# A change to a kernel

A Trainium2 kernel in raw Bass. Each change is traced through the code before it is run; then its result is given, and at the end why.

## The inputs

From the reference program:

~~~python
kernel_name = 'mk_decoder_postln_d1_seqx_r8_991e30'
~~~

The reference program's inputs, by name, type and shape:

~~~text
x: float32 [64, 128, 128]
ctx_768: float32 [64, 77, 96]
mask_BxS2_bf1: bool [64, 77]
L0_attn_W_qkv: float32 [128, 384]
L0_attn_b_qkv: float32 [384]
L0_attn_W_proj: float32 [128, 128]
L0_attn_b_proj: float32 [128]
L0_xattn_Wq: float32 [128, 128]
L0_xattn_Wk: float32 [96, 128]
L0_xattn_Wv: float32 [96, 128]
L0_xattn_Wo: float32 [128, 128]
L0_ffn_phi_w: float32 [2048, 128]
L0_ffn_phi_b: float32 [2048]
L0_ffn_expert_w: float32 [64, 128, 128]
L0_ffn_expert_b: float32 [64, 128]
~~~

## The kernel

This version passes the check below. Parts that the changes do not touch are left out, as marked.

~~~python
from contextlib import ExitStack
import numpy as np
import concourse.bass as bass
from concourse import mybir
ALU = mybir.AluOpType
ACT = mybir.ActivationFunctionType
X = mybir.AxisListType.X
F32 = mybir.dt.float32
F32R = mybir.dt.float32r
F16 = mybir.dt.float16
BF16 = mybir.dt.bfloat16
U8 = mybir.dt.uint8
B, S, D = 64, 128, 128
TOKENS = B * S
# ... lines 15 to 17 left out
EXPERTS, SLOTS = 64, 32
NP = EXPERTS * SLOTS
MADE = SLOTS // 2
# ... lines 21 to 32 left out
def reach(eng, sem, value):
    if not isinstance(value, int) or value > 0:
        eng.wait_ge(sem, value)
class Store:
    def __init__(self, nc, ctx, stage):
        self.nc, self.ctx, self.stage = nc, ctx, stage
    def sb(self, name, shape, dt=F32):
        return self.ctx.enter_context(self.nc.sbuf_tensor(f"{self.stage}_{name}", shape, dt))
    def ps(self, name, shape, dt=F32):
        return self.ctx.enter_context(self.nc.psum_tensor(f"{self.stage}_{name}", shape, dt))
    def sem(self, name):
        return self.ctx.enter_context(self.nc.semaphore(f"{self.stage}_{name}"))
def setup(nc, io, w):
    with ExitStack() as ctx:
        st = Store(nc, ctx, "setup")
# ... lines 48 to 56 left out
        loaded, cross_loaded, rep, folded, evac = (
            st.sem(n) for n in ("loaded", "cross_loaded", "rep", "folded", "evac"))
        block = ctx.enter_context(nc.Block())
# ... lines 60 to 63 left out
        def _(sync):
            for dst, src in loads:
                sync.dma_start(dst[:], src).then_inc(loaded, 16)
            sync.dma_start(w.mask[:], io["mask"]).then_inc(w.mask_loaded, 16)
        @block.scalar
        def _(act):
            for dst, src in cross_loads:
                act.dma_start(dst[:], src).then_inc(cross_loaded, 16)
            act.wait_ge(rep, 1)
            act.activation(warm[:], ones[:, 0:1], ACT.Exp)
        @block.vector
        def _(dve):
            dve.memset(ones[:], 1.0).then_inc(rep, 1)
            dve.memset(w.neg_half[:], -0.5)
            dve.memset(w.eps[:], EPS)
            dve.wait_ge(loaded, 16 * len(loads))
            dve.wait_ge(rep, 1)
            for n, c in enumerate((0, 2)):
                dve.tensor_scalar(brep[:, n, :], ones[:], bqkv[:, c:c + 1], None, ALU.mult).then_inc(rep, 1)
            dve.tensor_copy(w.ident16[:], w.ident)
            dve.tensor_scalar(w.neg_ident[:], w.ident, -1.0, None, ALU.mult)
            dve.wait_ge(cross_loaded, 16 * len(cross_loads))
            dve.tensor_scalar(w.xqs[:], w.xq[:], SCALE, None, ALU.mult)
            dve.wait_ge(folded, 1)
            dve.tensor_copy(w.m[:], pa[:, 0:128])
            dve.tensor_copy(w.w2a[:, 0:128], pa[:, 128:256])
            dve.tensor_copy(w.cvec[:], pb[:, 0:1])
            dve.tensor_copy(w.w2a[:, 128:129], pb[:, 1:2])
            dve.tensor_copy(w.beta[:], pb[:, 2:3])
            dve.tensor_copy(w.b2[:], pb[:, 128:256]).then_inc(evac, 1)
        @block.gpsimd
        def _(pool):
            pool.memset(w.xh[96:128].bitcast(F32), 1.0)
        @block.tensor
        def _(pe):
            pe.wait_ge(loaded, 16 * len(loads))
            pe.wait_ge(rep, 3)
            pe.matmul(pa[:, 0:128], wT[:, 0, :], wT[:, 1, :], start=True, stop=True)
            pe.matmul(pa[:, 128:256], wT[:, 2, :], wproj[:], start=True, stop=True)
            pe.matmul(pb[:, 0:1], wT[:, 1, :], bqkv[:, 0:1], start=True, stop=True)
            pe.matmul(pb[:, 1:2], wT[:, 0, :], bqkv[:, 1:2], start=True, stop=True)
            pe.matmul(pb[:, 2:3], brep[:, 0, :], bqkv[:, 1:2], start=True, stop=True)
            pe.matmul(pb[:, 128:256], brep[:, 1, :], wproj[:], start=True, stop=False)
            pe.matmul(pb[:, 128:256], ones[0:1, :], bproj[:], start=False, stop=True).then_inc(folded, 1)
def attention(nc, io, w):
    GB = 4
    GROUPS = B // GB
    x_in = io["x"].rearrange("(q b s) d -> q s b d", q=4, s=S)
    with ExitStack() as ctx:
        st = Store(nc, ctx, "attn")
# ... lines 114 to 120 left out
        mx = st.sb("mx", [128, GB])
        nb = [st.sb(f"nb{i}", [128, GB]) for i in range(2)]
        pr = [st.sb(f"pr{i}", [128, 512]) for i in range(2)]
        sums = [st.sb(f"sums{i}", [128, GB]) for i in range(2)]
        pT = [st.sb(f"pT{i}", [128, 512]) for i in range(2)]
        rinv = st.sb("rinv", [128, GB])
# ... lines 127 to 131 left out
        shift = [st.sb(f"shift{i}", [128, GB]) for i in range(2)]
        psU, psS, psT, psX = (st.ps(n, [128, 512]) for n in ("U", "S", "T", "X"))
# ... lines 134 to 148 left out
        block = ctx.enter_context(nc.Block())
# ... lines 150 to 155 left out
        def _(pool):
            for q in range(4):
                pool.dma_start(w.xres[:, q * 2048:(q + 1) * 2048].rearrange("s (b d) -> s b d", d=D), x_in[q])\
                    .then_inc(x_loaded[q], 16)
            pool.memset(w.xl[96:128].bitcast(F32), 0.0).then_inc(row_set, 1)
            pool.wait_ge(row_set, 1)
            for i in range(2):
                pool.tensor_copy(w.pack[i][:, :, 0:256], w.fill_row.unsqueeze(2).to_broadcast([128, 4, 256]))
                pool.memset(w.pack[i][:, :, 256:WIDE].bitcast(F32), 0.0).then_inc(w.pack_set, 1)
            for k in STEPS:
                for g in groups(k, 1):
                    pool.wait_ge(band_done, 3 * g + 1)
                    pool.tensor_tensor(band[4][:], band[1][:], band[2][:], ALU.add).then_inc(low_ready, 1)
                for g in groups(k, 3):
                    pool.wait_ge(mv_ready, g + 1)
                    pool.tensor_tensor(veps[:], mv[g % 2][:, :, 1], w.eps[:, 0:GB], ALU.add).then_inc(pool_chain, 1)
                    pool.wait_ge(pool_chain, g + 1)
                    reach(pool, x1_ready, g - 1)
                    pool.tensor_tensor(rstd[g % 2][:], veps[:], w.neg_half[:, 0:GB], ALU.pow).then_inc(rstd_ready, 1)
        @block.sync
        def _(sync):
            for g in range(GROUPS):
                reach(sync, s_made, g - 1)
                sync.dma_start(xTg[g % 2][:], io["xT"][:, residual(g)]).then_inc(xT_loaded[g % 2], 16)
                if g == 1:
                    sync.wait_ge(fill_made, 1)
                    sync.dma_start(w.fill_by_batch, w.fills[:]).then_inc(w.fill_stored, 16)
            for r in range(3):
                sync.dma_start(w.cg[r][:], io["ctxT"][:, r * 2 * JP:(r + 1) * 2 * JP]).then_inc(w.c_loaded[r], 16)
            sync.wait_ge(w.pack_set, 2)
            sync.wait_ge(w.fill_stored, 16)
            for r in FIRST:
                sync.wait_ge(w.low_ready, r + 1)
                store_and_pack(sync, w, r)
        @block.tensor
        def _(pe):
# ... lines 192 to 239 left out
        def _(act):
# ... lines 241 to 280 left out
        def _(dve):
# ... lines 282 to 284 left out
            for k in STEPS:
# ... lines 286 to 338 left out
                for g in groups(k, 3):
                    dve.wait_ge(rstd_ready, g + 1)
                    reach(dve, x1_ready, g - 1)
                    dve.scalar_tensor_tensor(out=shift[g % 2][:], in0=mv[g % 2][:, :, 0], scalar=-1.0,
                                             in1=rstd[g % 2][:], op0=ALU.mult, op1=ALU.mult).then_inc(shift_ready, 1)
                for g in groups(k, 1):
                    dve.wait_ge(mx_done, g + 1)
                    dve.tensor_scalar(nb[g % 2][:], mx[:], -0.5, None, ALU.mult).then_inc(f_ready, 1)
                for r in [k - GROUPS] if k - GROUPS in FIRST else []:
                    dve.wait_ge(w.high_ready, r + 1)
                    dve.tensor_tensor(w.qk[:, 1, :], psU[:, 0:WIDE], w.qk[:, 0, :], ALU.subtract).then_inc(w.low_ready, 1)
def store_and_pack(sync, w, r):
# ... lines 351 to 357 left out
    high, low = (w.halves[r % 2, i].rearrange("(e q) c -> e q c", q=4) for i in range(2))
# ... lines 359 to 361 left out
def attend_context(nc, io, w):
# ... lines 363 to 365 left out
    with ExitStack() as ctx:
        st = Store(nc, ctx, "cross")
# ... lines 368 to 372 left out
        mx = [st.sb(f"mx{i}", [128, 128], F32R) for i in range(2)]
# ... lines 374 to 391 left out
        qk_made, high_ready, low_ready, t_made = w.qk_made, w.high_ready, w.low_ready, w.t_made
        kd_ready, v_made, vd_ready = (st.sem(n) for n in ("kd_ready", "v_made", "vd_ready"))
        s_made, mx_ready, m_made, mT_ready, e_ready, av_made, rs_ready, oT_ready = (
            st.sem(n) for n in ("s_made", "mx_ready", "m_made", "mT_ready", "e_ready", "av_made", "rs_ready",
                                "oT_ready"))
        pj_made, y_done, st_done, mv_ready, ve_done, rstd_ready, x2_kept, xT_made, xh_ready, xl_ready = (
            st.sem(n) for n in ("pj_made", "y_done", "st_done", "mv_ready", "ve_done", "rstd_ready",
                                "x2_kept", "xT_made", "xh_ready", "xl_ready"))
        diff_done, w_made, wh_done = (st.sem(n) for n in ("diff_done", "w_made", "wh_done"))
        consts_set, vd_clear, od_set, pT_set = (st.sem(n) for n in ("consts_set", "vd_clear", "od_set", "pT_set"))
        block = ctx.enter_context(nc.Block())
# ... lines 403 to 415 left out
        def _(sync):
            def load_context(r):
                sync.wait_ge(v_made, r - 2)
                sync.dma_start(cg[r % 3][:], io["ctxT"][:, r * 2 * JP:(r + 1) * 2 * JP]).then_inc(c_loaded[r % 3], 16)
            for r in range(2, PAIRS):
                if r + 1 < PAIRS:
                    load_context(r + 1)
                if r == 4:
                    sync.dma_start(w.phi[:], io["phi"].rearrange("(c r) d -> r c d", r=128)).then_inc(w.phi_loaded, 16)
                    sync.dma_start(w.bias[:], io["phi_b"]).then_inc(w.phi_loaded, 16)
                sync.wait_ge(low_ready, r + 1)
                store_and_pack(sync, w, r)
        @block.tensor
        def _(pe):
            held = []
            def take_bank(reader, count):
                for sem, value in held:
                    pe.wait_ge(sem, value)
# ... lines 434 to 445 left out
            def turn_max(n):
                pe.wait_ge(mx_ready, 2 * n + 2)
                take_bank(mT_ready, n + 1)
                pe.matmul(psM[:, 0:128], mx[n % 2][:], w.neg_ident[:], start=True, stop=True).then_inc(m_made, 1)
# ... lines 450 to 453 left out
            def turn_x2(n):
                pe.wait_ge(x2_kept, n + 1)
                take_bank(xl_ready, n + 1)
                pe.transpose(psM[:, 0:128], w.xres[:, tokens(n)], w.ident).then_inc(xT_made, 1)
            def scores(n, half):
# ... lines 459 to 461 left out
                pe.wait_ge(kd_ready, 2 * n + half + 1)
# ... lines 463 to 476 left out
            def shift(n):
                pe.wait_ge(mT_ready, n + 1)
                for q in range(4):
                    for i in range(4):
                        gr = slice(32 * i, 32 * i + 32)
                        ins = pe.matmul(psP[:, i, q, :], pick[gr, q, 0:J], mT[gr, :], start=False, stop=True,
                                        skip_group_check=True)
                ins.then_inc(t_made, 1)
            def values(n, part):
                if part == 0:
                    pe.wait_ge(vd_ready, n // 2 + 1)
                    pe.wait_ge(e_ready, n + 1)
# ... lines 489 to 493 left out
            def sums(n, part):
# ... lines 495 to 500 left out
            def turn_weights(c):
                pe.wait_ge(diff_done, c + 1)
                pe.wait_ge(e_ready, B)
# ... lines 504 to 543 left out
        def _(act):
            def exponentials(n, half):
                if half == 0:
                    act.wait_ge(t_made, n + 1)
                    reach(act, av_made, n - 1)
                hs = slice(2 * half, 2 * half + 2)
                ins = act.activation(pT[n % 2][0:J, hs, :, :], psP[:, hs, :, :], ACT.Exp)
                if half == 1:
                    ins.then_inc(e_ready, 1)
            def weights_high(c):
                b = slice(c * 512, (c + 1) * 512)
                act.wait_ge(w_made, c + 1)
                act.copy(w.w1h[:, b], psW[:, b]).then_inc(wh_done, 1)
            for n in STEPS:
# ... lines 558 to 567 left out
                for r in projected(n):
                    act.wait_ge(qk_made, r + 1)
                    reach(act, stored, 16 * r)
                    act.copy(qk[:, 0, :], psM[:, 0:WIDE]).then_inc(high_ready, 1)
# ... lines 572 to 583 left out
                if is_batch(n - 4):
                    act.wait_ge(xT_made, n - 3)
                    act.copy(w.xh[0:127, tokens(n - 4)], psM[0:127, 0:128]).then_inc(xh_ready, 1)
        @block.vector
        def _(dve):
            for i in range(2):
                dve.memset(mx[i][:].bitcast(F32), 0.0)
            dve.tensor_copy(pick[:], w.sel.unsqueeze(2).to_broadcast([128, 4, JP])).then_inc(consts_set, 1)
# ... lines 592 to 594 left out
            def split_low(r):
                dve.wait_ge(high_ready, r + 1)
                dve.tensor_tensor(qk[:, 1, :], psM[:, 0:WIDE], qk[:, 0, :], ALU.subtract)\
                    .then_inc(low_ready, 1)
            def peak(n, half):
                dve.wait_ge(s_made, 2 * n + half + 1)
                if half == 0:
                    reach(dve, m_made, n - 1)
                dve.tensor_reduce(mx[n % 2][:].rearrange("t (i q) -> t q i", i=4)[:, 2 * half:2 * half + 2, :],
                                  psS[:, :, 0:HW].rearrange("p q (i t) -> p q i t", i=4), X, ALU.max)\
                    .then_inc(mx_ready, 1)
            def add_residual(n):
                dve.wait_ge(pj_made, n + 1)
                reach(dve, x2_kept, n - 1)
                dve.tensor_tensor(y[n % 2][:], psM[:, 0:128], w.xres[:, tokens(n)], ALU.add).then_inc(y_done, 1)
# ... lines 610 to 615 left out
            def invert_sums(n):
                dve.wait_ge(av_made, n + 1)
                reach(dve, oT_ready, n)
                dve.reciprocal(rs[:], psO[:, 1, :]).then_inc(rs_ready, 1)
# ... lines 620 to 623 left out
            def divide(n):
                dve.wait_ge(rs_ready, n + 1)
                reach(dve, pj_made, n - 1)
                dve.tensor_tensor(oT[n % 2][:], psO[:, 0, :], rs[:], ALU.mult).then_inc(oT_ready, 1)
# ... lines 628 to 670 left out
        def _(pool):
# ... lines 672 to 674 left out
            def set_ones():
                pool.memset(od[:], 0.0).then_inc(od_set, 1)
                pool.wait_ge(od_set, 1)
                pool.memset(blocks(od[0:J].unsqueeze(1)), 1.0).then_inc(od_set, 1)
# ... lines 679 to 688 left out
            def normalise(n):
                pool.wait_ge(mv_ready, n + 1)
                pool.tensor_tensor(veps[:], mv[n % 2][:, 1:2], w.eps[:, 0:1], ALU.add).then_inc(ve_done, 1)
# ... lines 692 to 695 left out
                pool.tensor_scalar(w.xres[:, tokens(n)], y[n % 2][:], mv[n % 2][:, 0:1], rstd[n % 2][:],
                                   ALU.subtract, ALU.mult).then_inc(x2_kept, 1)
# ... lines 698 to 707 left out
def gather_slots(nc, io, w, psX):
    TILES = TOKENS // 128
    UNITS = 2 * TILES
    KEEPS = 3
    with ExitStack() as ctx:
        st = Store(nc, ctx, "gather")
        mx = [st.sb(f"mx{i}", [128, 2, 16], F32R) for i in range(2)]
        e = [st.sb(f"e{i}", [128, 2, 16, 32]) for i in range(2)]
        rsum = [st.sb(f"rsum{i}", [128, 32]) for i in range(2)]
        rinv = [st.sb(f"rinv{i}", [128, 32]) for i in range(2)]
# ... lines 718 to 723 left out
        psL = [st.ps(f"L{i}", [128, 2, 512]) for i in range(2)]
        x2h_ready, x2l_ready = st.sem("x2h_ready"), st.sem("x2l_ready")
        (l_made, low_max, mx_ready, kept, shifted, e_ready, sum_done, rinv_ready, d_ready, d_read, dh_ready, dl_ready,
         x_made) = (
            st.sem(n) for n in ("l_made", "low_max", "mx_ready", "kept", "shifted", "e_ready", "sum_done", "rinv_ready",
                                "d_ready", "d_read", "dh_ready", "dl_ready", "x_made"))
        stored = [st.sem(f"stored{i}") for i in range(KEEPS)]
        block = ctx.enter_context(nc.Block())
# ... lines 732 to 737 left out
        def _(sync):
            sync.dma_start(w.we[:], io["expert_w"].rearrange("n d h -> d n h")).then_inc(w.we_loaded, 16)
            sync.dma_start(w.beT[:], io["expert_bT"]).then_inc(w.be_loaded, 16)
            for u in range(UNITS):
                sync.wait_ge(kept, 2 * u + 2)
                sync.dma_start(w.kept[rows(u), u % 2], keep[u % KEEPS][:]).then_inc(stored[u % KEEPS], 16)
            for i in range(KEEPS):
                sync.wait_ge(stored[i], 16 * len(range(i, UNITS, KEEPS)))
        @block.tensor
        def _(pe):
            for k in ORDER:
                for u in units(k, 0):
# ... lines 750 to 755 left out
                    ins.then_inc(l_made, 1)
                for u in units(k, 1):
                    pe.wait_ge(mx_ready, u + 1)
                    pe.wait_ge(kept, 2 * u + 2)
                    for i in range(2):
                        ins = pe.matmul(psL[u % 2][:, i, :], w.neg_ident[:],
                                        mx[u % 2][:, i, :].unsqueeze(2).to_broadcast([128, 16, 32]), start=False,
                                        stop=True, skip_group_check=True)
                    ins.then_inc(shifted, 1)
                for u in units(k, 4):
                    t, j, first, last = u // 2, u % 2, u < 2, u >= UNITS - 2
                    pe.wait_ge(d_ready, u + 1)
                    pe.matmul(psX[:, 2 * j + 1, :], w.xres[:, rows(u)], dd[u % 4][:, 1, :], start=first, stop=last)\
# ... lines 769 to 771 left out
                    out = psX[:, 2 * j, :]
                    pe.matmul(out, x2h[t % 2][:], dh[j][:], start=first, stop=False)
                    pe.matmul(out, x2h[t % 2][:], dl[j][:], start=False, stop=False)
                    pe.matmul(out, x2l[t % 2][:], dh[j][:], start=False, stop=last).then_inc(x_made, 1)
        @block.scalar
        def _(act):
            def keep_bank(u, i):
                act.copy(keep[u % KEEPS][:, :, 16 * i:16 * i + 16],
                         psL[u % 2][:, i, :].rearrange("t (n p) -> t p n", n=16)[:, MADE:SLOTS, :]).then_inc(kept, 1)
            for k in ORDER:
                for u in units(k, 0):
                    act.wait_ge(l_made, u + 1)
                    reach(act, stored[u % KEEPS], 16 * (u // KEEPS))
                    keep_bank(u, 1)
                for u in units(k, 1):
                    act.wait_ge(shifted, u + 1)
                    reach(act, d_ready, u - 1)
                    act.activation(e[u % 2][:], psL[u % 2][:].rearrange("p i (n s) -> p i n s", n=16), ACT.Exp)\
                        .then_inc(e_ready, 1)
# ... lines 791 to 801 left out
        @block.vector
        def _(dve):
            for k in ORDER:
                for u in units(k, 0):
                    by_expert = psL[u % 2][:].rearrange("p i (n s) -> p i n s", n=16)
                    dve.wait_ge(l_made, u + 1)
                    reach(dve, shifted, u - 1)
                    dve.tensor_reduce(mx[u % 2][:, 0, :], by_expert[:, 0], X, ALU.max).then_inc(low_max, 1)
                    dve.wait_ge(kept, 2 * u + 1)
                    dve.tensor_reduce(mx[u % 2][:, 1, :], by_expert[:, 1], X, ALU.max).then_inc(mx_ready, 1)
                for u in units(k, 1):
                    dve.wait_ge(e_ready, u + 1)
                    reach(dve, rinv_ready, u - 1)
                    dve.tensor_reduce(rsum[u % 2][:].rearrange("p (i n) -> p i n", i=2), e[u % 2][:], X, ALU.add)\
                        .then_inc(sum_done, 1)
                    dve.wait_ge(sum_done, u + 1)
                    reach(dve, d_ready, u - 1)
                    dve.reciprocal(rinv[u % 2][:], rsum[u % 2][:]).then_inc(rinv_ready, 1)
                for u in units(k, 2):
                    t = u // 2
                    if u % 2 == 0:
                        dve.wait_ge(x2h_ready, t + 1)
                        reach(dve, x_made, u - 2)
                        dve.tensor_tensor(x2l[t % 2][:], w.xres[:, rows(u)], x2h[t % 2][:], ALU.subtract)\
                            .then_inc(x2l_ready, 1)
        @block.gpsimd
        def _(pool):
            for k in ORDER:
                for u in units(k, 3):
                    pool.wait_ge(dh_ready, u + 1)
                    reach(pool, x_made, u - 1)
                    pool.tensor_tensor(dl[u % 2][:], dd[u % 4][:, 0, :], dh[u % 2][:], ALU.subtract).then_inc(dl_ready, 1)
                for u in units(k, 1):
                    pool.wait_ge(rinv_ready, u + 1)
                    reach(pool, d_read, u - 3)
                    reach(pool, dl_ready, u - 3)
                    pool.tensor_tensor(
# ... lines 839 to 845 stand in the diff
        stats = st.sb("stats", [128, 16, 6])
        mv = st.sb("mv", [128, 16, 2])
# ... lines 848 to 863 stand in the diff
        def _(dve):
            for c in range(4):
                dve.tensor_scalar(xt[:, c, :], psX[:, c, :], 65000.0, -33000.0, ALU.min, ALU.max).then_inc(xt_ready, 1)
            def statistics(c):
                dve.wait_ge(t_made, c + 1)
                for k in PARTS[c]:
                    ins = dve.bn_stats(stats[:, k, :], psT[:, k, :])
                ins.then_inc(st_done, 1)
                dve.wait_ge(st_done, c + 1)
                dve.memset(w.scratch[:], 0.0)
                for k in PARTS[c]:
                    ins = dve.bn_aggr(mv[:, k, :], stats[:, k, :])
# ... lines 876 to 881 stand in the diff
                ins.then_inc(n_ready, 1)
            for c in range(4):
                statistics(c)
# ... lines 885 to 908 stand in the diff
                pe.wait_ge(zT_ready, c + 1)
                for g in range(16):
                    out = psY[g % 4 * 32:g % 4 * 32 + 32, c, g // 4 * 128:(g // 4 + 1) * 128]
                    ins = pe.matmul(out, zT[:, c, g * 32:(g + 1) * 32], w.we[:, 16 * c + g, :], start=True, stop=True)
                ins.then_inc(y_made, 1)
            def turn_products(c):
                pe.wait_ge(y_ready, c + 1)
                for k in PARTS[c]:
                    ins = pe.transpose(psT[:, k, :], y[:, k, :], w.ident)
                ins.then_inc(yT_made, 1)
            def turn_ordered(c):
                pe.wait_ge(yT_ready, 4)
                for k in PARTS[c]:
                    ins = pe.transpose(psT[:, k, :], yT[:, k * 128:(k + 1) * 128], w.ident)
                ins.then_inc(yk_made, 1)
            for c in range(4):
                pe.wait_ge(xt_ready, c + 1)
# ... lines 926 to 931 stand in the diff
                for k in PARTS[c]:
                    ins = pe.transpose(psT[:, k, :], z[:, k, :], w.ident)
                ins.then_inc(zT_made, 1)
                if c > 0:
# ... lines 936 to 941 stand in the diff
            for c in range(4):
                turn_ordered(c)
        @block.scalar
        def _(act):
            def keep_products(c):
                act.wait_ge(y_made, c + 1)
                act.copy(y[:, 4 * c:4 * c + 4, :], psY[:, c, :].rearrange("s (k h) -> s k h", k=4)).then_inc(y_ready, 1)
            for c in range(4):
                p = slice(4 * c, 4 * c + 4)
                act.wait_ge(n_ready, c + 1)
                act.activation(z[:, p, :], n[:, p, :], ACT.Tanh).then_inc(z_ready, 1)
                act.wait_ge(zT_made, c + 1)
                act.copy(zT[:, c, :], psT[:, p, :].rearrange("d k s -> d (k s)")).then_inc(zT_ready, 1)
# ... lines 955 to 978 stand in the diff
        mv = [st.sb(f"mv{i}", [128, 2]) for i in range(2)]
        veps = st.sb("veps", [128, 1])
# ... lines 981 to 996 stand in the diff
            return [k - lag] if 0 <= k - lag < UNITS else []
        def tiles(k, lag):
            return [(k - lag) // 2] if (k - lag) % 2 == 0 and 0 <= k - lag < UNITS else []
# ... lines 1000 to 1013 stand in the diff
                    sync.dma_start(out[p * 256:(p + 1) * 256, :].rearrange("(b s) d -> s b d", b=2), res[p % 2][:])\
                        .then_inc(stored[p % 2], 16)
            for i in range(2):
                sync.wait_ge(stored[i], 16 * (TILES // 4))
        @block.tensor
# ... lines 1019 to 1036 stand in the diff
                    if u % 2 == 0:
                        reach(pe, y_done, t - 1)
                    for c in range(8):
                        ins = pe.matmul(psY[t % 2][:, 0:128], cT[u % 2][:, c, :], w.yk[:, 8 * (u % 2) + c, :],
                                        start=(u % 2 == 0 and c == 0), stop=(u % 2 == 1 and c == 7))
                    ins.then_inc(cT_read, 1)
                for u in units(k, 2):
# ... lines 1044 to 1050 stand in the diff
            for k in ORDER:
                for u in units(k, 3):
                    act.wait_ge(cT_made, u + 1)
# ... lines 1054 to 1068 stand in the diff
                        act.wait_ge(stored[t // 2 % 2], 16 * (t // 4))
                    act.activation(res[t // 2 % 2][:, t % 2, :], y[t % 2][:], ACT.Identity, bias=shift[t % 2][:],
# ... lines 1071 to 1101 stand in the diff
                    dve.tensor_tensor(y[t % 2][:], psY[t % 2][:, 0:128], w.xres[:, t * 128:(t + 1) * 128], ALU.add)\
                        .then_inc(y_done, 1)
                    dve.wait_ge(y_done, t + 1)
                    dve.bn_stats(stats[:], y[t % 2][:]).then_inc(st_done, 1)
                    dve.wait_ge(st_done, t + 1)
# ... lines 1107 to 1131 stand in the diff
                    pool.wait_ge(ve_done, t + 1)
                    reach(pool, res_ready, t - 1)
                    pool.tensor_tensor(rstd[t % 2][:], veps[:], w.neg_half[:, 0:1], ALU.pow).then_inc(rstd_ready, 1)
                    pool.wait_ge(rstd_ready, t + 1)
                    pool.tensor_scalar(shift[t % 2][:], mv[t % 2][:, 0:1], -1.0, rstd[t % 2][:], ALU.mult, ALU.mult)\
                        .then_inc(shift_ready, 1)
class Weights:
    pass
def decoder_block(nc, io, out):
    with ExitStack() as ctx:
        st = Store(nc, ctx, "kept")
        w = Weights()
        x1T_space = ExitStack()
        w.xres = st.sb("xres", [128, TOKENS])
        w.xh = st.sb("xh", [128, TOKENS], F32R)
        w.xl = st.sb("xl", [128, TOKENS], F32R)
        w.consts = st.sb("consts", [128, C_END])
        w.ident = w.consts[:, C_IDENT:C_ROW]
# ... lines 1150 to 1153 left out
        w.neg_ident = st.sb("neg_ident", [128, 128], F32R)
# ... lines 1155 to 1157 left out
        w.c_loaded = [st.sem(f"c_loaded{i}") for i in range(3)]
        w.mask_loaded, w.fill_stored = st.sem("mask_loaded"), st.sem("fill_stored")
        w.phi_loaded, w.we_loaded, w.be_loaded = (st.sem(n) for n in ("phi_loaded", "we_loaded", "be_loaded"))
        w.phi = st.sb("phi", [128, 16, 128])
        w.bias = st.sb("bias", [128, 16])
        with ExitStack() as first:
            sf = Store(nc, first, "first")
            w.x1T = x1T_space.enter_context(nc.sbuf_tensor("first_x1T", [128, TOKENS], F32, side="right"))
# ... lines 1166 to 1176 left out
            w.halves = nc.dram_tensor("first_halves", (2, 2, 128, wide), F32, kind="Internal").ap()
            w.qk_made, w.high_ready, w.low_ready, w.stored, w.pack_set, w.t_made = (
                sf.sem(n) for n in ("qk_made", "high_ready", "low_ready", "stored", "pack_set", "t_made"))
            w.packed = [sf.sem("packed0"), sf.sem("packed1")]
            setup(nc, io, w)
# ... lines 1182 to 1189 stand in the diff
        w.kept = nc.dram_tensor("kept_logits", (TOKENS, 2, SLOTS - MADE, 32), F32, kind="Internal").ap()
        with ExitStack() as banks:
            sl = Store(nc, banks, "slots")
            psX = sl.ps("X", [128, 4, 512])
# ... lines 1194 to 1201 stand in the diff
    get = lambda name: np.asarray(inputs[name])
    x = get("x").reshape(TOKENS, D)
    context = np.zeros((B, JP, CD), np.float32)
    context[:, :J] = get("ctx_768")
    by_dim = np.arange(D).reshape(4, 32).T.reshape(D)
    host = {
# ... lines 1208 to 1211 left out
        "phi": get("L0_ffn_phi_w"), "phi_b": get("L0_ffn_phi_b").reshape(16, 128).T,
# ... lines 1213 to 1225 left out
~~~

## The check

Each version is built for the chip and then run in the instruction-level simulator with its race detector on. The run must end, and the outputs must be finite and agree with the reference within bounds. A version can fail by a data race, a semaphore race, a deadlock, NaN or inf, wrong values, a read of memory that it has not written, or a refusal by the build. The simulator fills memory that was never written with NaN and refuses most reads of bytes that still belong to an earlier tile. The race detector takes semaphore waits and drains, with what follows from them, as order. Queue order serves between TensorE's matmuls and transposes, except in the row-tile case below; on another engine it does not order a compute instruction's write after an earlier compute instruction's read, whatever the distance. It also counts as data races, when nothing orders them, two engines on one PSUM bank and 32-partition quadrant, reads included; two matmuls from different row tiles of one tiling mode into one bank and quadrant; and two Pool instructions in which different Q7 cores both read or both write the same 16 partitions, the cores being counted from each operand's start partition. A wait on an engine's compute instruction covers its earlier compute instructions. Most reads of SBUF or PSUM bytes last written under another tensor's name are refused, padding included.

## Change 1, to the kernel above

~~~diff
--- before.py
+++ after.py
@@ -839,7 +839,7 @@
                         dd[u % 4][:].rearrange("p i (n s) -> p i n s", n=16), e[u % 2][:],
                         rinv[u % 2][:].rearrange("p (i n) -> p i n", i=2).unsqueeze(3).to_broadcast([128, 2, 16, 32]),
                         ALU.mult).then_inc(d_ready, 1)
-def run_experts(nc, w, psX):
+def run_experts(nc, w, psX, mix):
     with ExitStack() as ctx:
         st = Store(nc, ctx, "expert")
         xt = st.sb("xt", [128, 4, 512])
@@ -848,16 +848,17 @@
         veps = st.sb("veps", [128, 16])
         rstd = st.sb("rstd", [128, 16])
         n = st.sb("n", [128, 16, 128])
-        z = st.sb("z", [128, 16, 128])
+        z = w.phi
         zT = st.sb("zT", [128, 4, 512])
         y = n
         yT = xt[:].rearrange("h c x -> h (c x)")
         psT = st.ps("T", [128, 16, 128])
-        psY = psX
+        psY = psT[:].rearrange("s (c k) h -> s c (k h)", c=4)
         (xt_ready, t_made, st_done, mv_ready, ve_done, rstd_ready, n_ready, z_ready, zT_made, zT_ready, y_made,
          y_ready, yT_made, yT_ready, yk_made) = (
             st.sem(n) for n in ("xt_ready", "t_made", "st_done", "mv_ready", "ve_done", "rstd_ready", "n_ready",
                                 "z_ready", "zT_made", "zT_ready", "y_made", "y_ready", "yT_made", "yT_ready", "yk_made"))
+        w2_ready = st.sem("w2_ready")
         block = ctx.enter_context(nc.Block())
         PARTS = [range(4 * c, 4 * c + 4) for c in range(4)]
         @block.vector
@@ -876,6 +877,7 @@
                 ins.then_inc(mv_ready, 1)
             def normalise(c):
                 dve.wait_ge(rstd_ready, c + 1)
+                dve.wait_ge(w2_ready, 2)
                 for k in PARTS[c]:
                     ins = dve.tensor_scalar(n[:, k, :], psT[:, k, :], mv[:, k, 0:1], rstd[:, k:k + 1],
                                             ALU.subtract, ALU.mult)
@@ -885,24 +887,37 @@
                 if c > 0:
                     normalise(c - 1)
             normalise(3)
+            mix.peaks(dve, 0)
             dve.wait_ge(w.be_loaded, 16)
             for c in range(4):
+                if c == 2:
+                    mix.invert_sums(dve, 0)
+                if c == 3:
+                    mix.invert_sums(dve, 1)
                 dve.wait_ge(yT_made, c + 1)
                 dve.tensor_tensor(yT.rearrange("h (p n) -> h p n", n=EXPERTS)[:, :, 16 * c:16 * c + 16],
                                   psT[:, 4 * c:4 * c + 4, :].rearrange("h k (g p) -> h p (k g)", p=SLOTS),
                                   w.beT[:, 16 * c:16 * c + 16].unsqueeze(1).to_broadcast([128, SLOTS, 16]),
                                   ALU.add).then_inc(yT_ready, 1)
+            mix.peaks(dve, 1)
         @block.gpsimd
         def _(pool):
             for low, high in ((w.w1h, w.w2h), (w.w1l, w.w2l)):
                 pool.tensor_copy(high[:].rearrange("d (p n) -> d n p", n=EXPERTS),
-                                 low[:].rearrange("d (n p) -> d n p", n=EXPERTS)[:, :, 0:MADE])
+                                 low[:].rearrange("d (n p) -> d n p", n=EXPERTS)[:, :, 0:MADE]).then_inc(w2_ready, 1)
             for c in range(4):
                 p = slice(4 * c, 4 * c + 4)
                 pool.wait_ge(mv_ready, c + 1)
                 pool.tensor_tensor(veps[:, p], mv[:, p, 1], w.eps[:, p], ALU.add).then_inc(ve_done, 1)
                 pool.wait_ge(ve_done, c + 1)
                 pool.tensor_tensor(rstd[:, p], veps[:, p], w.neg_half[:, p], ALU.pow).then_inc(rstd_ready, 1)
+            mix.lower(pool, 0)
+            mix.divide(pool, 0)
+            mix.divide(pool, 1)
+        @block.sync
+        def _(sync):
+            mix.load(sync, 0)
+            mix.load(sync, 1)
         @block.tensor
         def _(pe):
             def products(c):
@@ -926,6 +941,10 @@
                 for k in PARTS[c]:
                     ins = pe.transpose(psT[:, k, :], xt[:, c, k % 4 * 128:(k % 4 + 1) * 128], w.ident)
                 ins.then_inc(t_made, 1)
+            pe.wait_ge(xt_ready, 4)
+            pe.wait_ge(w2_ready, 2)
+            mix.logits(pe, 0)
+            mix.logits(pe, 1)
             pe.wait_ge(w.we_loaded, 16)
             for c in range(4):
                 pe.wait_ge(z_ready, c + 1)
@@ -936,6 +955,7 @@
                     products(c - 1)
                 if c > 1:
                     turn_products(c - 2)
+            mix.shift(pe, 0)
             products(3)
             turn_products(2)
             turn_products(3)
@@ -955,24 +975,99 @@
                 if c > 1:
                     keep_products(c - 2)
             keep_products(2)
+            mix.exponentials(act, 0, 0)
             keep_products(3)
+            mix.exponentials(act, 0, 1)
             for c in range(4):
                 act.wait_ge(yk_made, c + 1)
                 act.copy(w.yk[:, 4 * c:4 * c + 4, :], psT[:, 4 * c:4 * c + 4, :])
-def mix_slots(nc, w, out):
+class Mix:
     TILES = TOKENS // 128
     UNITS = 2 * TILES
     READS = 3
+    EARLY = 2
+    def __init__(self, nc, ctx, w, psX):
+        st = Store(nc, ctx, "mix")
+        self.w = w
+        self.read = [st.sb(f"read{i}", [128, 2, 16, 32]) for i in range(self.READS)]
+        self.high = [st.sb(f"high{i}", [128, 16]) for i in range(2)]
+        self.less = [st.sb(f"less{i}", [128, 2, 16, 32]) for i in range(2)]
+        self.mx = [st.sb(f"mx{i}", [128, 16], F32R) for i in range(2)]
+        self.e = [st.sb(f"e{i}", [128, 16, EXPERTS]) for i in range(2)]
+        self.sums = [st.sb(f"sums{i}", [128, 16]) for i in range(2)]
+        self.rinv = [st.sb(f"rinv{i}", [128, 16]) for i in range(2)]
+        self.cc = [st.sb(f"c{i}", [128, 16, EXPERTS]) for i in range(2)]
+        self.psL = [psX[:, 0:2, :], psX[:, 2:4, :]]
+        (self.l_made, self.mx_ready, self.shifted, self.lowered, self.high_ready, self.less_ready, self.e_ready,
+         self.sum_done, self.rinv_ready, self.c_ready, self.cT_made) = (
+            st.sem(n) for n in ("l_made", "mx_ready", "shifted", "lowered", "high_ready", "less_ready", "e_ready",
+                                "sum_done", "rinv_ready", "c_ready", "cT_made"))
+        self.loaded = [st.sem(f"loaded{i}") for i in range(self.READS)]
+    def load(self, sync, t):
+        reach(sync, self.less_ready, t - self.READS + 1)
+        sync.dma_start(self.read[t % self.READS][:], self.w.kept[t * 128:(t + 1) * 128])\
+            .then_inc(self.loaded[t % self.READS], 16)
+    def logits(self, pe, t):
+        w, at = self.w, slice(t * 128, t * 128 + 128)
+        reach(pe, self.e_ready, 2 * t - 3)
+        for n, (xs, ws) in enumerate(((w.xh, w.w2h), (w.xl, w.w2h), (w.xh, w.w2l))):
+            for i in range(2):
+                ins = pe.matmul(self.psL[t % 2][:, i, :], xs[:, at], ws[:, 512 * i:512 * i + 512],
+                                start=n == 0, stop=n == 2)
+        ins.then_inc(self.l_made, 1)
+    def shift(self, pe, t):
+        pe.wait_ge(self.mx_ready, t + 1)
+        pe.matmul(self.psL[t % 2][:, 0, :], self.w.neg_ident[:],
+                  self.mx[t % 2][:, 0:8].unsqueeze(2).to_broadcast([128, 8, EXPERTS]),
+                  start=False, stop=True, skip_group_check=True).then_inc(self.shifted, 1)
+    def exponentials(self, act, t, half):
+        reach(act, self.c_ready, 2 * t - 1 + half)
+        if half == 0:
+            act.wait_ge(self.shifted, t + 1)
+            act.wait_ge(self.lowered, t + 1)
+            act.activation(self.e[0][:].rearrange("t p n -> t (p n)"),
+                           self.psL[t % 2].rearrange("t i x -> t (i x)"), ACT.Exp).then_inc(self.e_ready, 1)
+        else:
+            act.wait_ge(self.less_ready, t + 1)
+            act.activation(self.e[1][:].rearrange("t p (i n) -> t i p n", i=2), self.less[t % 2][:], ACT.Exp)\
+                .then_inc(self.e_ready, 1)
+    def peaks(self, dve, t):
+        mx = self.mx[t % 2]
+        dve.wait_ge(self.l_made, t + 1)
+        reach(dve, self.shifted, t - 1)
+        reach(dve, self.lowered, t - 1)
+        dve.tensor_reduce(mx[:].rearrange("t (i p) -> t i p", i=2),
+                          self.psL[t % 2].rearrange("t i (p n) -> t i p n", p=8), X, ALU.max).then_inc(self.mx_ready, 1)
+        dve.wait_ge(self.loaded[t % self.READS], 16 * (t // self.READS + 1))
+        reach(dve, self.less_ready, t - 1)
+        dve.tensor_reduce(self.high[t % 2][:], self.read[t % self.READS][:].rearrange("t i p n -> t p i n"),
+                          mybir.AxisListType.XY, ALU.max).then_inc(self.high_ready, 1)
+        dve.wait_ge(self.mx_ready, t + 1)
+        second = self.psL[t % 2][:, 1, :].rearrange("t (p n) -> t p n", p=8)
+        dve.tensor_tensor(second, second, mx[:, 8:16].bitcast(F32).unsqueeze(2).to_broadcast([128, 8, EXPERTS]),
+                          ALU.subtract).then_inc(self.lowered, 1)
+    def invert_sums(self, dve, u):
+        dve.wait_ge(self.e_ready, u + 1)
+        dve.tensor_reduce(self.sums[u % 2][:], self.e[u % 2][:], X, ALU.add).then_inc(self.sum_done, 1)
+        dve.wait_ge(self.sum_done, u + 1)
+        reach(dve, self.c_ready, u - 1)
+        dve.reciprocal(self.rinv[u % 2][:], self.sums[u % 2][:]).then_inc(self.rinv_ready, 1)
+    def lower(self, pool, t):
+        pool.wait_ge(self.high_ready, t + 1)
+        reach(pool, self.e_ready, 2 * t - 2)
+        pool.tensor_tensor(self.less[t % 2][:], self.read[t % self.READS][:],
+                           self.high[t % 2][:].unsqueeze(1).unsqueeze(3).to_broadcast([128, 2, 16, 32]),
+                           ALU.subtract).then_inc(self.less_ready, 1)
+    def divide(self, pool, u):
+        pool.wait_ge(self.rinv_ready, u + 1)
+        reach(pool, self.cT_made, u - 1)
+        pool.tensor_tensor(self.cc[u % 2][:], self.e[u % 2][:],
+                           self.rinv[u % 2][:].unsqueeze(2).to_broadcast([128, 16, EXPERTS]), ALU.mult)\
+            .then_inc(self.c_ready, 1)
+def mix_slots(nc, w, mix, out):
+    TILES, UNITS, READS, EARLY = mix.TILES, mix.UNITS, mix.READS, mix.EARLY
     with ExitStack() as ctx:
-        st = Store(nc, ctx, "mix")
-        read = [st.sb(f"read{i}", [128, 2, 16, 32]) for i in range(READS)]
-        high = [st.sb(f"high{i}", [128, 16]) for i in range(2)]
-        less = [st.sb(f"less{i}", [128, 2, 16, 32]) for i in range(2)]
-        mx = [st.sb(f"mx{i}", [128, 16], F32R) for i in range(2)]
-        e = [st.sb(f"e{i}", [128, 16, EXPERTS]) for i in range(2)]
-        sums = [st.sb(f"sums{i}", [128, 16]) for i in range(2)]
-        rinv = [st.sb(f"rinv{i}", [128, 16]) for i in range(2)]
-        cc = [st.sb(f"c{i}", [128, 16, EXPERTS]) for i in range(2)]
+        st = Store(nc, ctx, "last")
         cT = [st.sb(f"cT{i}", [128, 8, 128]) for i in range(2)]
         y = [st.sb(f"y{i}", [128, 128]) for i in range(2)]
         stats = st.sb("stats", [128, 6])
@@ -981,16 +1076,12 @@
         rstd = [st.sb(f"rstd{i}", [128, 1]) for i in range(2)]
         shift = [st.sb(f"shift{i}", [128, 1]) for i in range(2)]
         res = [st.sb(f"res{i}", [128, 2, 128]) for i in range(2)]
-        psL = [st.ps(f"L{i}", [128, 2, 512]) for i in range(2)]
         psT = st.ps("T", [128, 8, 128])
         psY = [st.ps(f"Y{i}", [128, 512]) for i in range(2)]
-        (l_made, mx_ready, shifted, lowered, high_ready, less_ready, e_ready, sum_done, rinv_ready, c_ready, cT_made, cT_ready,
-         cT_read) = (
-            st.sem(n) for n in ("l_made", "mx_ready", "shifted", "lowered", "high_ready", "less_ready", "e_ready", "sum_done",
-                                "rinv_ready", "c_ready", "cT_made", "cT_ready", "cT_read"))
+        cT_made, c_ready, less_ready = mix.cT_made, mix.c_ready, mix.less_ready
+        cT_ready, cT_read = st.sem("cT_ready"), st.sem("cT_read")
         y_done, st_done, mv_ready, ve_done, rstd_ready, shift_ready, res_ready = (
             st.sem(n) for n in ("y_done", "st_done", "mv_ready", "ve_done", "rstd_ready", "shift_ready", "res_ready"))
-        loaded = [st.sem(f"loaded{i}") for i in range(READS)]
         stored = [st.sem("stored0"), st.sem("stored1")]
         block = ctx.enter_context(nc.Block())
         def units(k, lag):
@@ -1000,14 +1091,9 @@
         ORDER = range(UNITS + 9)
         @block.sync
         def _(sync):
-            def load(t):
-                reach(sync, less_ready, t - READS + 1)
-                sync.dma_start(read[t % READS][:], w.kept[t * 128:(t + 1) * 128]).then_inc(loaded[t % READS], 16)
-            for t in range(READS - 1):
-                load(t)
             for t in range(TILES + 4):
                 if t + READS - 1 < TILES:
-                    load(t + READS - 1)
+                    mix.load(sync, t + READS - 1)
                 if t >= 4 and t % 2 == 0:
                     p = (t - 4) // 2
                     sync.wait_ge(res_ready, 2 * p + 2)
@@ -1019,18 +1105,11 @@
         def _(pe):
             for k in ORDER:
                 for t in tiles(k, 0):
-                    at = slice(t * 128, t * 128 + 128)
-                    reach(pe, e_ready, 2 * t - 3)
-                    for n, (xs, ws) in enumerate(((w.xh, w.w2h), (w.xl, w.w2h), (w.xh, w.w2l))):
-                        for i in range(2):
-                            ins = pe.matmul(psL[t % 2][:, i, :], xs[:, at], ws[:, 512 * i:512 * i + 512],
-                                            start=n == 0, stop=n == 2)
-                    ins.then_inc(l_made, 1)
+                    if t >= EARLY:
+                        mix.logits(pe, t)
                 for t in tiles(k, 1):
-                    pe.wait_ge(mx_ready, t + 1)
-                    pe.matmul(psL[t % 2][:, 0, :], w.neg_ident[:],
-                              mx[t % 2][:, 0:8].unsqueeze(2).to_broadcast([128, 8, EXPERTS]),
-                              start=False, stop=True, skip_group_check=True).then_inc(shifted, 1)
+                    if t >= 1:
+                        mix.shift(pe, t)
                 for u in units(k, 4):
                     t = u // 2
                     pe.wait_ge(cT_ready, u + 1)
@@ -1044,7 +1123,7 @@
                     pe.wait_ge(c_ready, u + 1)
                     reach(pe, cT_ready, u)
                     for c in range(8):
-                        ins = pe.transpose(psT[:, c, :], cc[u % 2][:, 2 * c:2 * c + 2, :], w.ident)
+                        ins = pe.transpose(psT[:, c, :], mix.cc[u % 2][:, 2 * c:2 * c + 2, :], w.ident)
                     ins.then_inc(cT_made, 1)
         @block.scalar
         def _(act):
@@ -1054,15 +1133,9 @@
                     reach(act, cT_read, u - 1)
                     act.copy(cT[u % 2][:], psT[:]).then_inc(cT_ready, 1)
                 for t in tiles(k, 1):
-                    reach(act, c_ready, 2 * t - 1)
-                    act.wait_ge(shifted, t + 1)
-                    act.wait_ge(lowered, t + 1)
-                    act.activation(e[0][:].rearrange("t p n -> t (p n)"),
-                                   psL[t % 2][:].rearrange("t i x -> t (i x)"), ACT.Exp).then_inc(e_ready, 1)
-                    reach(act, c_ready, 2 * t)
-                    act.wait_ge(less_ready, t + 1)
-                    act.activation(e[1][:].rearrange("t p (i n) -> t i p n", i=2), less[t % 2][:], ACT.Exp)\
-                        .then_inc(e_ready, 1)
+                    if t >= 1:
+                        mix.exponentials(act, t, 0)
+                        mix.exponentials(act, t, 1)
                 for t in tiles(k, 8):
                     act.wait_ge(shift_ready, t + 1)
                     if t >= 4:
@@ -1071,31 +1144,13 @@
                                    scale=rstd[t % 2][:]).then_inc(res_ready, 1)
         @block.vector
         def _(dve):
-            def invert_sums(u):
-                dve.wait_ge(e_ready, u + 1)
-                dve.tensor_reduce(sums[u % 2][:], e[u % 2][:], X, ALU.add).then_inc(sum_done, 1)
-                dve.wait_ge(sum_done, u + 1)
-                reach(dve, c_ready, u - 1)
-                dve.reciprocal(rinv[u % 2][:], sums[u % 2][:]).then_inc(rinv_ready, 1)
             for k in ORDER:
                 for t in tiles(k, 2):
-                    invert_sums(2 * t + 1)
+                    if t >= 1:
+                        mix.invert_sums(dve, 2 * t + 1)
                 for t in tiles(k, 0):
-                    dve.wait_ge(l_made, t + 1)
-                    reach(dve, shifted, t - 1)
-                    reach(dve, lowered, t - 1)
-                    dve.tensor_reduce(mx[t % 2][:].rearrange("t (i p) -> t i p", i=2),
-                                      psL[t % 2][:].rearrange("t i (p n) -> t i p n", p=8), X, ALU.max)\
-                        .then_inc(mx_ready, 1)
-                    dve.wait_ge(loaded[t % READS], 16 * (t // READS + 1))
-                    reach(dve, less_ready, t - 1)
-                    dve.tensor_reduce(high[t % 2][:], read[t % READS][:].rearrange("t i p n -> t p i n"),
-                                      mybir.AxisListType.XY, ALU.max).then_inc(high_ready, 1)
-                    dve.wait_ge(mx_ready, t + 1)
-                    second = psL[t % 2][:, 1, :].rearrange("t (p n) -> t p n", p=8)
-                    dve.tensor_tensor(second, second,
-                                      mx[t % 2][:, 8:16].bitcast(F32).unsqueeze(2).to_broadcast([128, 8, EXPERTS]),
-                                      ALU.subtract).then_inc(lowered, 1)
+                    if t >= EARLY:
+                        mix.peaks(dve, t)
                 for t in tiles(k, 7):
                     dve.wait_ge(cT_read, 2 * t + 2)
                     reach(dve, res_ready, t - 1)
@@ -1107,25 +1162,18 @@
                     dve.memset(w.scratch[:], 0.0)
                     dve.bn_aggr(mv[t % 2][:], stats[:]).then_inc(mv_ready, 1)
                 for t in tiles(k, 1):
-                    invert_sums(2 * t)
+                    if t >= 1:
+                        mix.invert_sums(dve, 2 * t)
         @block.gpsimd
         def _(pool):
-            def divide(u):
-                pool.wait_ge(rinv_ready, u + 1)
-                reach(pool, cT_made, u - 1)
-                pool.tensor_tensor(cc[u % 2][:], e[u % 2][:],
-                                   rinv[u % 2][:].unsqueeze(2).to_broadcast([128, 16, EXPERTS]), ALU.mult)\
-                    .then_inc(c_ready, 1)
             for k in ORDER:
                 for t in tiles(k, 2):
-                    divide(2 * t)
-                    divide(2 * t + 1)
+                    if t >= 1:
+                        mix.divide(pool, 2 * t)
+                        mix.divide(pool, 2 * t + 1)
                 for t in tiles(k, 1):
-                    pool.wait_ge(high_ready, t + 1)
-                    reach(pool, e_ready, 2 * t - 2)
-                    pool.tensor_tensor(less[t % 2][:], read[t % READS][:],
-                                       high[t % 2][:].unsqueeze(1).unsqueeze(3).to_broadcast([128, 2, 16, 32]),
-                                       ALU.subtract).then_inc(less_ready, 1)
+                    if t >= 1:
+                        mix.lower(pool, t)
                 for t in tiles(k, 7):
                     pool.wait_ge(mv_ready, t + 1)
                     pool.tensor_tensor(veps[:], mv[t % 2][:, 1:2], w.eps[:, 0:1], ALU.add).then_inc(ve_done, 1)
@@ -1182,8 +1230,10 @@
             attention(nc, io, w)
             x1T_space.close()
             over = lambda name, shape: ctx.enter_context(nc.sbuf_tensor(f"over_{name}", shape, F32R, side="right"))
-            w.w1h, w.w1l = over("w1h", [128, NP]), over("w1l", [128, NP])
             w.w2h, w.w2l = over("w2h", [128, EXPERTS * MADE]), over("w2l", [128, EXPERTS * MADE])
+            w1_space = ExitStack()
+            w.w1h, w.w1l = (w1_space.enter_context(nc.sbuf_tensor(f"over_w1{n}", [128, NP], F32R, side="right"))
+                            for n in "hl")
             with nc.sbuf_tensor("over_diff", [128, 16, 128], F32, side="right") as w.diff:
                 attend_context(nc, io, w)
         w.yk = w.phi
@@ -1194,8 +1244,11 @@
             w.we = sl.sb("we", [128, EXPERTS, 128])
             w.beT = sl.sb("beT", [128, EXPERTS])
             gather_slots(nc, io, w, psX)
-            run_experts(nc, w, psX)
-        mix_slots(nc, w, out)
+            w1_space.close()
+            with ExitStack() as spaces:
+                mix = Mix(nc, spaces, w, psX)
+                run_experts(nc, w, psX, mix)
+                mix_slots(nc, w, mix, out)
 def kernel(**inputs):
     import concourse.bacc as bacc
     from concourse.bass_utils import run_bass_kernel_spmd
~~~

### Trace

1. Hunks in order.
- `run_experts` takes `mix`. `z = w.phi` replaces a buffer, `psY` becomes a view of `psT` instead of `psX`, and semaphore `w2_ready` is new.
- `normalise` waits `w2_ready` 2. DVE gains `peaks(0)`, `invert_sums(0)`, `invert_sums(1)` and `peaks(1)`.
- The Pool copies increment `w2_ready`; Pool gains `lower(0)`, `divide(0)`, `divide(1)`. Sync gains `load(0)`, `load(1)`.
- PE gains two waits, `logits(0)`, `logits(1)` and `shift(0)`; ACT gains two exponentials.
- Class `Mix` holds the former mix buffers, with `psL` now psX banks 0-1 and 2-3.
- `mix_slots` skips the early work (`t >= EARLY`, `t >= 1`).
- w2 is allocated before w1 on the right side, and w1 is closed before `run_experts`.

2. Freed w1. Pool still reads `low[:]`, which is w1h/w1l, after `w1_space.close()`. Can anything land on those bytes first? Left-side order is the Mix buffers, then xt, stats, mv, veps, rstd, n, zT. The last two are 8192 + 8192 = 16384 bytes per partition, and w1h + w1l is also 8192 + 8192 = 16384, directly below w2. If the whole set fits under w2, everything before n therefore ends at or below the start of w1. Of these, only n and zT can overlap it. The unguarded `mix.load` DMAs and the xt writes are clear.

3. n is written after `dve.wait_ge(w2_ready, 2)`, and both Pool copies increment by 1. zT is written by ACT after its `n_ready` wait, hence after the same point. Pool reads w1 under its own name before any overwrite. The right-side release order is diff, then w1l, w1h, then w2: a proper stack.

4. Does it fit? Known left bytes: xres, xh, xl 98304; phi 8192; bias 64; neg_ident 512; we 32768; beT 256: 140096. Mix: read 12288, less 8192, e 8192, cc 8192, four small pairs 512: 37376. Expert: 8192 + 384 + 128 + 64 + 64 + 16384 = 25216. With w2's 8192 that is 210880. The Trainium skill gives about 208 KiB usable, 212992. That leaves about 2 KiB for consts, ident16, eps, neg_half, scratch and the like. Of these, ident takes 512 and the visible others look small; C_END and the left-out lines hide the exact sum. This remains a moderate risk.

5. PSUM space. In `run_experts`: psX 4 banks + psT 16·128·4 = 8192 bytes, 4 banks: 8. In `mix_slots`: psX 4 + psT 2 + two psY: 8. Both fit.

6. psY over psT, bank c. Does `products(c)` overwrite something unread? The chain is: transposes of xt (`t_made`), statistics and `normalise` (`n_ready`), tanh (`z_ready`), z transposes (`zT_made`), the ACT copy (`zT_ready`), then products behind `pe.wait_ge(zT_ready, c + 1)`. `keep_products` waits `y_made` and raises `y_ready`, on which `turn_products(c)` waits. DVE reads behind `yT_made`, and `turn_ordered` waits `yT_ready` 4. Every change of engine on bank c has its wait. The products use start=True over all 128 rows of K, in column tiles only, so no row-tile conflict arises and nothing needs the earlier written-bits.

7. z on phi, later yk. phi's readers lie in an earlier block. z is written behind `n_ready` and read by PE behind `z_ready`. The yk copies wait `yk_made`, a later PE instruction than every z transpose, so the overwrite is ordered. The tensor name and dtype are those of phi throughout.

8. psX handover. Logits(0) writes banks 0,1 and logits(1) banks 2,3, after `pe.wait_ge(xt_ready, 4)`, so all four DVE reads of psX are done. w2 is complete by `w2_ready` 2. `reach(e_ready, -3)` and `-1` emit nothing, and both bank pairs are free then.

9. peaks(0) waits `l_made` 1, reads banks 0,1, raises `mx_ready` 1, waits `loaded[0]` 16, reduces read[0], then subtracts in bank 1. Could shift(0) collide? It writes bank 0 after `mx_ready` 1, when the only DVE read of bank 0 has finished; the subtraction is bank 1. Bank 0's bits are still set, since no intervening matmul goes to that bank, so start=False adds. Exponential(0,0) waits `shifted` 1 and `lowered` 1. peaks(1), on banks 2,3, shares no bank with ACT on 0,1.

10. Deadlock test.
- PE reaches shift(0) after `turn_products(1)`, which needs `y_ready` 2; ACT gives that in its c = 3 trip, before any exponential. `mx_ready` 1 needs DVE past `normalise(3)`, independent of later PE work.
- ACT then does keep 2, exp(0,0), keep 3 (`products(3)` follows shift(0)), and exp(0,1), which needs `less_ready` 1 from Pool `lower(0)`, behind `high_ready` 1.
- DVE at c = 2 waits `e_ready` 1, and at c = 3 `e_ready` 2. Neither ACT step waits on DVE's yT work.
- Pool divides wait `rinv_ready` 1 and 2; their `cT_made` values are -1 and 0, so no wait. No cycle appears.

11. Entry to `mix_slots`. Values held: l_made 2, mx_ready 2, lowered 2, high_ready 2, shifted 1, e_ready 2, rinv_ready 2, c_ready 2, less_ready 1. Sync starts with load(2) into fresh read[2]; load(3) waits `less_ready` 1 before reusing read[0].
- k=2: PE transposes cc[0].
- k=3: shift(1) accumulates on bank 2, whose bits logits(1) set; Pool lower(1), exp(1,0) waits c_ready 1, exp(1,1) waits c_ready 2 and less_ready 2, DVE inverts unit 2 at e_ready 3.
- k=4: logits(2) waits e_ready 1; DVE inverts unit 3, then peaks(2); Pool divide(2) waits cT_made 1.

No step was skipped or run twice.

12. Middle and last. t=10: logits waits e_ready 17, so exp(8,0) has finished with psL[0]; DVE's `lowered` 9 precedes it. For t=63 the load is issued at loop trip 61, and `loaded[0]` must reach 16·22 = 352, matching tiles 0, 3, …, 63. `stored` totals 16·16 per buffer, unchanged.

13. Operands. `psL` entries are AP slices, indexed and rearranged as before; Pool touches SBUF only; the DVE subtraction has one PSUM input. Mix and "last" names differ, and Mix semaphores live across both blocks with increasing counts.

14. Weighing: no ordering or value fault was found. The riskiest new access is the n write over freed w1, closed by `dve.wait_ge(w2_ready, 2)`; the remaining doubt is the SBUF sum with about 2 KiB for unseen tensors. The forecast is that the version passes.

Verdict before the run: it passes the check (chance of passing: 80 in 100).

### Result

The version passed the check. It also gave the right result on a Trainium2 chip.

## Why change 1 passed

A near version was refused by the build:

~~~text
AssertionError: ran out of SBUF while allocating tensor expert_n (dt.float32[128, 16, 128]); need 8192B, have 960B (base=203808, top=204768)
  line 1272, in kernel: decoder_block(nc, io, out)
  line 1246, in decoder_block: run_experts(nc, w, psX, mix)
  line 850, in run_experts: n = st.sb("n", [128, 16, 128])
  line 40, in sb: return self.ctx.enter_context(self.nc.sbuf_tensor(f"{self.stage}_{name}", shape, dt))
~~~

From that version to this one:

~~~diff
--- before.py
+++ after.py
@@ -878,4 +878,5 @@
             def normalise(c):
                 dve.wait_ge(rstd_ready, c + 1)
+                dve.wait_ge(w2_ready, 2)
                 for k in PARTS[c]:
                     ins = dve.tensor_scalar(n[:, k, :], psT[:, k, :], mv[:, k, 0:1], rstd[:, k:k + 1],
@@ -1230,6 +1231,8 @@
             x1T_space.close()
             over = lambda name, shape: ctx.enter_context(nc.sbuf_tensor(f"over_{name}", shape, F32R, side="right"))
-            w.w1h, w.w1l = over("w1h", [128, NP]), over("w1l", [128, NP])
             w.w2h, w.w2l = over("w2h", [128, EXPERTS * MADE]), over("w2l", [128, EXPERTS * MADE])
+            w1_space = ExitStack()
+            w.w1h, w.w1l = (w1_space.enter_context(nc.sbuf_tensor(f"over_w1{n}", [128, NP], F32R, side="right"))
+                            for n in "hl")
             with nc.sbuf_tensor("over_diff", [128, 16, 128], F32, side="right") as w.diff:
                 attend_context(nc, io, w)
@@ -1242,4 +1245,5 @@
             w.beT = sl.sb("beT", [128, EXPERTS])
             gather_slots(nc, io, w, psX)
+            w1_space.close()
             with ExitStack() as spaces:
                 mix = Mix(nc, spaces, w, psX)
~~~

The tightest place is SBUF, because the `Mix` buffers now live beside the expert buffers. The near version held `w1h` and `w1l` (8192 bytes each) until the end, and the build stopped at `expert_n`: "need 8192B, have 960B (base=203808, top=204768)".

Allocating `w2h`, `w2l` first and calling `w1_space.close()` moves the top to 204768 + 16384 = 221152. Then n takes 203808 to 212000 and zT 212000 to 220192, leaving 960 bytes. The builder's limits here come from the message; the sizes come from the code.

The saved space is still being read: Pool's `tensor_copy` reads `low[:]` after the close. In `run_experts` only n and zT reach the old w1 bytes, which start at 204768. The first n write follows `dve.wait_ge(w2_ready, 2)`, and each of the two copies increments `w2_ready` once. `dve.wait_ge(rstd_ready, c + 1)` also comes from a Pool instruction after both copies, and by the check's stated rule a wait covers earlier ones, so the added wait likely only makes that order explicit. zT is written after `n_ready`. A version with the close but without the added wait was not run.

The trace in hindsight. Steps 2 to 4 decided it. The sum of 210880 bytes recounts, and the message settles the doubt left by the unseen tensors: about 1120 bytes of them are on the left (taking the 16 KiB of DMA scratch to lie below them), and the fit has 960 bytes to spare. Step 3's order holds, though it names only `w2_ready` and leaves out that `rstd_ready` already comes after the copies. Step 7's remark that phi's readers lie in an earlier block rested on left-out lines; the pass agrees with it. The pass also supports the wait chains traced in steps 6 and 8 to 12.

To carry over. When a buffer is released early to make room while another engine still reads it, add up which later tensors reach its bytes, and find the wait that puts their first write after the last read.
